# A change to a kernel

A Trainium2 kernel in raw Bass. Each change is traced through the code before it is run; then its result is given, and at the end why.

## The inputs

From the reference program:

~~~python
kernel_name = 'mk_sandwich_d1_jaxref_r8_205f3d'
~~~

The reference program's inputs, by name, type and shape:

~~~text
L0_attn_x: float32 [2, 1024, 128]
L0_attn_Wq: float32 [128, 128]
L0_attn_Wk: float32 [128, 128]
L0_attn_Wv: float32 [128, 256]
L0_attn_Wg: float32 [128, 256]
L0_attn_Wgk1: float32 [128, 16]
L0_attn_Wgk2: float32 [16, 128]
L0_attn_bgk2: float32 [128]
L0_attn_Wo: float32 [256, 128]
L0_attn_rms_w: float32 [64]
L0_ffn_wqkv: float32 [2, 128, 1536]
L0_ffn_q_scale: float32 [2, 64]
L0_ffn_k_scale: float32 [2, 64]
L0_ffn_wo: float32 [2, 512, 128]
L0_ffn_ln_g: float32 [2, 128]
L0_ffn_ln_b: float32 [2, 128]
L0_ffn_w1: float32 [2, 128, 682]
L0_ffn_b1: float32 [2, 682]
L0_ffn_w2: float32 [2, 341, 128]
L0_ffn_b2: float32 [2, 128]
~~~

## The kernel

This version passes the check below. Parts that the changes do not touch are left out, as marked.

~~~python
from contextlib import ExitStack
import concourse.bass as bass
from concourse import mybir
F32 = mybir.dt.float32
BF16 = mybir.dt.bfloat16
U32 = mybir.dt.uint32
ALU = mybir.AluOpType
ACT = mybir.ActivationFunctionType
AX = mybir.AxisListType
P = 128
EPS = 1e-5
LN2 = 0.6931471805599453
def wait(engine, semaphore, count):
    if isinstance(count, int) and count <= 0:
        return
    engine.wait_ge(semaphore, count)
def build_program(nc, x, Wq, Wk, Wv, Wg, Wgk1, Wgk2, bgk2, Wo, rms_w,
# ... lines 18 to 22 left out
    NP = TILES_PER_BATCH
# ... lines 24 to 40 left out
    with ctx:
        def sb(name, cols, dt=F32):
            return ctx.enter_context(nc.sbuf_tensor(name, [P, cols], dt))
        def sems(names):
            return {k: ctx.enter_context(nc.semaphore(k)) for k in names.split()}
# ... lines 46 to 96 left out
        probs = sb("probs", 2 * AH * P)
        gate_sig, kd_tok = probs[:, 0:VW], probs[:, VW:VW + 2 * PW]
        gk_soft, gk_min, logsig, cum = (probs[:, AH * P + i * PW:AH * P + (i + 1) * PW] for i in range(4))
        st_x = sb("st_x", 2 * B * 6)
        mv_x = sb("mv_x", 2 * B * 2)
        ln_x = sb("ln_x", 2 * B)
        rstd_x = sb("rstd_x", 2 * B)
        dlast = sb("dlast", 2 * B * 2)
        dec_q = sb("dec_q", PW)
        dec_k = sb("dec_k", PW)
        state = sb("state", 2 * 2 * B * GDV)
        u_0 = sb("u_0", B * GDV)
        u_1 = sb("u_1", B * GDV)
        o_ss = sb("o_ss", B * GH)
        o_ln = sb("o_ln", B * GH)
        o_r = sb("o_r", B * GH)
        st_y = sb("st_y", 2 * B * 6)
        mv_y = sb("mv_y", 2 * B * 2)
        ln_y = sb("ln_y", 2 * B)
        rstd_y = sb("rstd_y", 2 * B)
        yn = sb("yn", 2 * PW)
        st_f = sb("st_f", 2 * B * 6)
        mv_f = sb("mv_f", 2 * B * 2)
        ln_f = sb("ln_f", 2 * B)
        rstd_f = sb("rstd_f", 2 * B)
        h_t = sb("h_t", B * (T + 1))
        sq = sb("sq", 2 * INNER)
        ss = sb("ss", 2 * AH)
        ssc = sb("ssc", 2 * AH)
        ss_ln = sb("ss_ln", 2 * AH)
        inv = sb("inv", 2 * AH)
        rot1 = sb("rot1", 2 * INNER)
        rot2 = sb("rot2", 2 * INNER)
        qr = sb("qr", 2 * 2 * INNER)
        qk_t = sb("qk_t", 3 * 2 * INNER)
        VC = DH + 1
        v_cur = sb("v_cur", 2 * AH * VC)
        v_mix = sb("v_mix", 4 * AH * VC)
        neg_max = sb("neg_max", AH)
        probs_t = sb("probs_t", AH * P)
        row_rec = sb("row_rec", AH)
        o_n = sb("o_n", INNER)
        o_t = sb("o_t", INNER)
        hcat = sb("hcat", 4 * D)
        st_z = sb("st_z", 6)
        mv_z = sb("mv_z", 2)
        ln_z = sb("ln_z", 1)
        rstd_z = sb("rstd_z", 1)
        zn = sb("zn", 2 * P)
        st_o = sb("st_o", NT * 6)
        mv_o = sb("mv_o", NT * 2)
        ln_o = sb("ln_o", NT)
        rstd_o = sb("rstd_o", NT)
# ... lines 150 to 156 stand in the diff
            "gin_ready gexp_ready glog_ready gsig_ready gate_ready gk_done kabs_ready kexp_ready "
            "ksoft_ready gmin_ready logsig_ready cum_ready dlast_ready decq_ready deck_ready qg_ready kd_ready "
            "at_done half_done kdt_done atm_ready kdtok_ready kv_done u0_ready u1_ready s0_ready s1_ready intra_done go_done "
            "osq_ready oss_ready oln_ready or_ready og1_ready og2_ready ogt_done ogt_ready y_done y_stats y_aggr "
            "y_ln y_rstd yn_ready x1_ready f_stats f_aggr f_ln f_rstd xf_ready "
            "table_ready cos_ready xtr_done ht_ready qk_done rot_ready sq_ready ss_ready ssc_ready ssl_ready inv_ready "
            "add_ready qr_ready qkt_done qkt_ready v_done vcur_ready vlow_ready vup_ready sc_done max_ready sub_ready "
            "p_ready pt0_done pt1_done pt0_ready pt1_ready pv_done rec_ready on_ready ot_done ot_ready wo_done mid_ready "
            "z_stats z_aggr z_ln z_rstd half_ready zn_ready zt_done z_ready "
            "h1_done gelu_ready hid_ready h2_done ffn_ready sto_ready mvo_ready "
            "lno_ready rstdo_ready shifto_ready xo_ready xo_act_ready res_ready last_res_ready")
        def h_cols(n):
            at = (n % B) * (T + 1) + (n // B) * P
            return h_t[:, at:at + P]
        block = ctx.enter_context(nc.Block())
        def iterate(engine, step, first=-2, end=NT + 2, before={}):
            for k in range(first, end):
                if k in before:
                    before[k]()
                step(k, k % 2)
        def staged(fn, k, parity, lag, *args):
            n = k + lag
            if isinstance(n, int) and not 0 <= n < NT:
                return
            fn(n, (parity + lag) % 2, *args)
        def paired(fn, k, lag):
            if 0 <= k + lag < NP:
                fn(k + lag, (k + lag) % 2)
        def pair_of(buf, t):
            return buf[:, t * PW:(t + 1) * PW]
        HC = B * 2 * CH
        def head_at(b, h):
            return (b * 2 + h // 2) * CH
        def y_cols(t):
            return bank[7][:, HC:HC + B * D] if t == NP - 1 else bank[0][:, PW:PW + B * D]
        def both(first, lo, hi):
            return psum[:, first * 512:(first + 2) * 512].rearrange("p (i x) -> p i x", i=2)[:, :, lo:hi]
        NG, FB = NT // GROUP, GROUP * P
        LAST = NT - 1
        def block_banks(i):
            return ((1, 2), (6, 7), (4, 5), (1, 2))[i] if i < 4 else ((6, 7), (4, 5))[i % 2]
        def product_bank(g, half):
            return 7 if (g, half) == (NG - 1, 1) else 3
        def capped(count, most):
            return min(count, most) if isinstance(count, int) else count
        @block.sync
        def _(sp):
            xv = x_in[:, :].rearrange("p (n d) -> p n d", d=D)
            for b in range(B):
                sp.dma_start(xv[:, b, :], x[b, 0:P, :]).then_inc(d["d_x0"], 16)
            sp.dma_start(consts[:, 0:P], square_consts[:, 0:P]).then_inc(d["d_ident"], 16)
            sp.dma_start(wgk1_sb[:, :], Wgk1).then_inc(d["d_low"], 16)
            sp.dma_start(wgk2_sb[0:RANK, :], Wgk2).then_inc(d["d_low"], 16)
            sp.dma_start(columns[:, 0:1], bgk2.rearrange("(p a) -> p a", a=1)).then_inc(d["d_gcols"], 16)
            for b in range(B):
                sp.dma_start(xv[:, B + b, :], x[b, P:2 * P, :]).then_inc(d["d_x1"], 16)
            sp.dma_start(consts[:, P:4 * P], square_consts[:, P:4 * P]).then_inc(d["d_const"], 16)
            for b in range(B):
                sp.dma_start(xv[:, 2 * B + b:NT:B, :],
                             x[b, 2 * P:T, :].rearrange("(t p) d -> p t d", p=P)).then_inc(d["d_x2"], 16)
            sp.dma_start(wout_sb[:, :].rearrange("p (c n) -> p c n", c=2),
                         Wo.rearrange("(c p) n -> p c n", p=P)).then_inc(d["d_out_w"], 16)
            for h2 in range(P // GDV):
                sp.dma_start(columns[h2 * GDV:(h2 + 1) * GDV, 1:2],
                             rms_w.rearrange("(p a) -> p a", a=1)).then_inc(d["d_rms"], 16)
            sp.dma_start(consts[:, 4 * P:7 * P], square_consts[:, 4 * P:7 * P]).then_inc(d["d_masks"], 16)
            for l in range(DEPTH):
                for i, src in enumerate((q_scale, k_scale)):
                    sp.dma_start(scales[:, (l * 2 + i) * DH:(l * 2 + i + 1) * DH],
                                 src[l, :].partition_broadcast(P)).then_inc(d["d_scales"], 16)
            sp.dma_start(cos_base[:, :], rotary_cos).then_inc(d["d_tab"], 16)
            sp.dma_start(sin_base[:, :], rotary_sin).then_inc(d["d_tab"], 16)
            sp.dma_start(wqkv_sb[:, :].rearrange("p (l n) -> p l n", l=DEPTH),
                         wqkv.rearrange("l k n -> k l n")).then_inc(d["d_qkv"], 16)
            sp.dma_start(wo_sb[:, :].rearrange("p (l c n) -> p l c n", l=DEPTH, c=PAIRS),
                         wo.rearrange("l (c p) n -> p l c n", p=P)).then_inc(d["d_qkv"], 16)
            sp.dma_start(w1_sb[:, :].rearrange("p (l n) -> p l n", l=DEPTH),
                         w1.rearrange("l k n -> k l n")).then_inc(d["d_ffn"], 16)
            w2v = w2_sb[:, :].rearrange("p (l c n) -> p l c n", l=DEPTH, c=NJ)
            for l in range(DEPTH):
                sp.dma_start(w2v[:, l, 0:NJ - 1, :],
                             w2[l, 0:(NJ - 1) * P, :].rearrange("(c p) n -> p c n", p=P)).then_inc(d["d_ffn"], 16)
                sp.dma_start(w2v[0:ROWS[-1], l, NJ - 1, :], w2[l, (NJ - 1) * P:HID, :]).then_inc(d["d_ffn"], 16)
                sp.dma_start(w2v[ROWS[-1]:ROWS[-1] + 1, l, NJ - 1, :], b2[l:l + 1, :]).then_inc(d["d_ffn"], 16)
            with nc.allow_non_contiguous_dma(reason="per-partition columns of the small vectors"):
                sp.dma_start(columns[:, 4:4 + DEPTH], ln_g.rearrange("l p -> p l")).then_inc(d["d_cols"], 16)
                sp.dma_start(columns[:, 4 + DEPTH:4 + 2 * DEPTH],
                               ln_b.rearrange("l p -> p l")).then_inc(d["d_cols"], 16)
                for l in range(DEPTH):
                    for half in range(2):
                        at = B1_AT + (l * 2 + half) * NJ
                        sp.dma_start(columns[:, at:at + NJ - 1],
                                       b1[l, half * HID:half * HID + (NJ - 1) * P].rearrange("(j p) -> p j", p=P)
                                       ).then_inc(d["d_cols"], 16)
                        sp.dma_start(columns[0:ROWS[-1], at + NJ - 1:at + NJ],
                                       b1[l, half * HID + (NJ - 1) * P:(half + 1) * HID].rearrange("(p a) -> p a", a=1)
                                       ).then_inc(d["d_cols"], 16)
            for l in range(DEPTH):
                for n in range(NT):
                    N = NT * l + n
                    at = (n % 4) * D
# ... lines 258 to 268 stand in the diff
                for b in range(B):
                    t0 = g * GROUP // B
                    sp.dma_start(out[b, t0 * P:(t0 + GROUP // B) * P, :].rearrange("(t p) d -> p t d", p=P),
                                 ov[:, g * GROUP + b:(g + 1) * GROUP:B, :]).then_inc(d["d_out"], 16)
            for i in range(2):
                sp.wait_ge(s["last_res_ready"], i + 1)
                t0 = TILES_PER_BATCH - 2 + i
                sp.dma_start(out[:, t0 * P:(t0 + 1) * P, :].rearrange("b p d -> p b d"),
                             ov[:, t0 * B:(t0 + 1) * B, :]).then_inc(d["d_out"], 16)
            sp.wait_ge(d["d_out"], 16 * (B * (NG - 1) + 2))
        @block.gpsimd
        def _(pool):
            pool.memset(v_cur[:, :].rearrange("p (h e) -> p h e", e=VC)[:, :, DH:VC], 1.0)
            pool.memset(v_mix[:, 0:2 * AH * VC], 0.0)
            pool.memset(middle[:, 0:2 * D], 0.0)
            for slot in range(2):
                at = (slot * NJ + NJ - 1) * GROUP * P
                pool.memset(hid[:, at:at + GROUP * P], 1.0)
            for b in range(B):
                ins = pool.memset(h_t[:, b * (T + 1):b * (T + 1) + 1], 0.0)
            ins.then_inc(s["zero_pool"], 1)
            pool.wait_ge(s["zero_pool"], 1)
            TB = TILES_PER_BATCH // 4
            def table_part(l, i, base_table, table, ready):
                c = slice(i * TB * 2 * DH, (i + 1) * TB * 2 * DH)
                sc_b = scales[:, l * 2 * DH:(l + 1) * 2 * DH].unsqueeze(1).to_broadcast([P, TB, 2 * DH])
                pool.tensor_tensor(table[:, c].rearrange("p (t c) -> p t c", c=2 * DH),
                                   base_table[:, c].rearrange("p (t c) -> p t c", c=2 * DH), sc_b, ALU.mult
                                   ).then_inc(s[ready], 1)
            def cos_part(l, i):
                table_part(l, i, cos_base, cos_t, "cos_ready")
            def sin_part(l, i):
                table_part(l, i, sin_base, sin_t, "table_ready")
            def first_cos_part():
                pool.wait_ge(d["d_tab"], 2 * 16)
                pool.wait_ge(d["d_scales"], 2 * DEPTH * 16)
                cos_part(0, 0)
            def decay_log(t, par):
                wait(pool, s["gmin_ready"], t + 1)
                wait(pool, s["ksoft_ready"], t + 1)
                wait(pool, s["cum_ready"], t)
                pool.tensor_tensor(logsig[:, :], gk_min[:, :], gk_soft[:, :], ALU.subtract
                                   ).then_inc(s["logsig_ready"], 1)
            def normalise_x(t, par):
                wait(pool, s["x_rstd"], t + 1)
                wait(pool, s["xt_done"], t - 1)
                for b in range(B):
                    at = par * B + b
                    ins = pool.tensor_scalar(xn[:, at * P:(at + 1) * P], tile_of(x_in, t * B + b),
                                             mv_x[:, 2 * at:2 * at + 1], rstd_x[:, at:at + 1], ALU.subtract, ALU.mult)
                ins.then_inc(s["xn_ready"], 1)
            def decayed(o, u, par, c):
                pool.tensor_tensor(o.rearrange("p (b v) -> p b v", b=B), u[:, :].rearrange("p (b v) -> p b v", b=B),
                                   dlast[:, par * 2 * B + c:(par + 1) * 2 * B:2].unsqueeze(2).to_broadcast([P, B, GDV]),
# ... lines 323 to 368 left out
            for l in range(DEPTH):
# ... lines 370 to 411 left out
                def rstd_of_z(n):
# ... lines 413 to 429 left out
                for n in (NT - 2, NT - 1):
                    rstd_of_z(n)
# ... lines 432 to 438 left out
        def _(pe):
# ... lines 440 to 442 left out
            def combine_gate_weights():
                pe.wait_ge(d["d_ident"], 16)
                pe.wait_ge(d["d_low"], 2 * 16)
# ... lines 446 to 464 left out
            def project_qk(t, par):
# ... lines 466 to 469 left out
                if t == 0:
                    pe.wait_ge(d["d_qk"], 2 * 16)
                mm(b_qk[:, PW:2 * PW], wqk_sb[:, P:2 * P], a)
                mm(b_qk[:, 0:PW], wqk_sb[:, 0:P], a).then_inc(s["proj_done"], 1)
            def project_vg(t, par):
# ... lines 475 to 477 left out
                if t == 0:
                    pe.wait_ge(d["d_vg"], 2 * 16)
# ... lines 480 to 620 left out
            for l in range(DEPTH):
# ... lines 622 to 698 left out
                    ins.then_inc(s["sc_done"], 1)
                def transpose_probs(n, par):
                    N = base + n
                    for a in range(2):
                        wait(pe, s["p_ready"], 2 * N + a + 1)
                        for c in range(PAIRS):
                            at = (par * AH + a * PAIRS + c) * P
                            ins = pe.transpose(p_sc[:, a * 512 + c * P:a * 512 + (c + 1) * P], probs[:, at:at + P], ident)
                        ins.then_inc(s[("pt0_done", "pt1_done")[a]], 1)
                def weigh_values(n, par):
                    N = base + n
                    wait(pe, s["qkt_ready"], capped(N + 2, base + NT))
                    wait(pe, s["vcur_ready"], N + 1)
                    wait(pe, s["vlow_ready"], N + 1)
                    wait(pe, s["vup_ready"], base + max(n - 1, 0))
                    for a in range(2):
                        wait(pe, s[("pt0_ready", "pt1_ready")[a]], N + 1)
                        for c in range(PAIRS):
                            for w in range(2):
                                v = ((n % 4) if w == 0 else par) * AH + 2 * c + a
                                at = (a * PAIRS + c) * P + w * W
                                ins = mm(p_turn[w * W:(w + 1) * W, a * 512 + c * VC:a * 512 + (c + 1) * VC],
                                         probs_t[:, at:at + W], (v_mix, v_cur)[w][:, v * VC:(v + 1) * VC])
                    ins.then_inc(s["pv_done"], 1)
                def transpose_o(n, par):
                    N = base + n
                    wait(pe, s["on_ready"], N + 1)
                    wait(pe, s["vcur_ready"], capped(N + 2, base + NT))
                    wait(pe, s["ot_ready"], N)
                    for c in range(PAIRS):
                        ins = pe.transpose(p_vo[:, c * P:(c + 1) * P], o_n[:, c * P:(c + 1) * P], ident)
                    ins.then_inc(s["ot_done"], 1)
                def project_o(n, par):
                    N = base + n
                    wait(pe, s["ot_ready"], N + 1)
                    wait(pe, s["ht_ready"], capped(N + 5, base + NT))
                    wait(pe, s["z_ready"], N - 2 if n < NT - 1 else N - 1)
                    wait(pe, s["mid_ready"], N)
                    for c in range(PAIRS):
                        ins = mm(p_mix[:, P:2 * P], o_t[:, c * P:(c + 1) * P], wo_sb[:, (l * PAIRS + c) * D:(l * PAIRS + c + 1) * D],
                                 start=(c == 0), stop=(c == PAIRS - 1))
                    ins.then_inc(s["wo_done"], 1)
                def transpose_z(n, par):
                    N = base + n
                    wait(pe, s["zn_ready"], N + 1)
                    wait(pe, s["mid_ready"], base + min(n + 3 if n < NT - 3 else n + 2, NT))
                    wait(pe, s["ht_ready"], capped(N + 7, base + NT))
                    wait(pe, s["z_ready"], N)
                    pe.transpose(p_mix[:, 3 * P:4 * P], zn[:, par * P:(par + 1) * P], ident).then_inc(s["zt_done"], 1)
                def attn_step(k, par, scored=True):
                    if scored:
                        staged(scores, k, par, 0)
                    staged(transpose_in, k, par, 3)
# ... lines 752 to 762 stand in the diff
                        transpose_z(last - 2, (last - 2) % 2)
                        if l == 0:
                            pe.wait_ge(d["d_ffn"], 16 * 7)
                        pe.wait_ge(s["rot_ready"], base + NT)
                        pe.wait_ge(s["sq_ready"], base + NT)
                    def second_block():
                        transpose_o(last, last % 2)
                        pe.wait_ge(s["pt0_ready"], base + NT)
                        pe.wait_ge(s["pt1_ready"], base + NT)
                    def third_block():
                        project_o(last, last % 2)
                        pe.wait_ge(s["on_ready"], base + NT)
                    feed_forward(l, (0, 1), {(0, 0): (first_block,), (0, 1): (second_block,), (0, 2): (third_block,),
                                             (1, 0): (lambda: transpose_z(last - 1, (last - 1) % 2),),
                                             (1, 2): (lambda: transpose_z(last, last % 2),)})
                def enter():
                    if l == 0:
                        pe.wait_ge(s["zero_pool"], 1)
                        pe.wait_ge(d["d_qkv"], 32)
                        pe.wait_ge(s["yn_ready"], NP - 1)
                    transpose_in(0, 0)
                def enter_on():
                    project_qk(0, 0)
                    transpose_in(1, 1)
                if l:
                    feed_forward(l - 1, range(2, NG), {(NG - 2, 1): (enter,), (NG - 2, 2): (enter_on,)})
                    project_qk(1, 1)
                    hidden_products(l - 1, NG - 1, 0)
                    transpose_qk(0, 0)
                    hidden_products(l - 1, NG - 1, 1)
                    transpose_in(2, 0)
                else:
                    enter()
                    enter_on()
                    gla_transpose_o(NP - 1, (NP - 1) % 2)
                    gla_project_out(NP - 1, (NP - 1) % 2)
                if l:
                    scores(0, 0)
                    project_v(0, 0)
                    iterate(pe, lambda k, par: attn_step(k, par, k > 0), first=0, end=NT)
                else:
                    iterate(pe, attn_step, first=-1, end=NT)
                drain()
            feed_forward(DEPTH - 1, range(2, NG), {})
            last_products(DEPTH - 1)
        @block.scalar
        def _(act):
            act.dma_start(wqk_sb[:, 0:P], Wq).then_inc(d["d_qk"], 16)
            act.dma_start(wqk_sb[:, P:2 * P], Wk).then_inc(d["d_qk"], 16)
            act.dma_start(wvg_sb[:, 0:GV], Wv).then_inc(d["d_vg"], 16)
            act.dma_start(wvg_sb[:, GV:2 * GV], Wg).then_inc(d["d_vg"], 16)
            act.preload_act_table_set("natural_log_exp_and_others")
            b_xg, b_qk, b_vg = bank[0][:, 0:PW], bank[1], psum[:, 1024:2048]
            def scale_out_weights():
                act.wait_ge(d["d_out_w"], 16)
                act.wait_ge(d["d_rms"], 2 * 16)
# ... lines 819 to 852 left out
            def decay_abs(t, par):
                if t == 0:
                    act.wait_ge(d["d_gcols"], 16)
# ... lines 856 to 957 left out
            act.wait_ge(d["d_cols"], 10 * 16)
            for l in range(DEPTH):
# ... lines 960 to 983 left out
                    act.activation(inv[:, :], ss_ln[:, :], ACT.Exp, scale=-0.5, bias=norm_bias_col
                                   ).then_inc(s["inv_ready"], 1)
                def copy_qk_t(n, par):
                    N = base + n
                    wait(act, s["qkt_done"], N + 1)
                    wait(act, s["sc_done"], N)
                    at = n % 3 * 2 * INNER
                    act.activation(qk_t[:, at:at + 2 * INNER], p_turn[:, :], ACT.Copy).then_inc(s["qkt_ready"], 1)
                def exponentials(n, par, a):
                    N = base + n
                    wait(act, s["sub_ready"], 2 * N + a + 1)
                    p = probs[:, par * AH * P + a * 512:par * AH * P + (a + 1) * 512]
                    act.activation(p, p, ACT.Exp).then_inc(s["p_ready"], 1)
                def copy_probs_t(n, par):
                    N = base + n
                    wait(act, s["pv_done"], N)
                    for a in range(2):
                        wait(act, s[("pt0_done", "pt1_done")[a]], N + 1)
                        act.activation(probs_t[:, a * 512:(a + 1) * 512], p_sc[:, a * 512:(a + 1) * 512], ACT.Copy
                                       ).then_inc(s[("pt0_ready", "pt1_ready")[a]], 1)
                def copy_o_t(n, par):
                    N = base + n
                    wait(act, s["ot_done"], N + 1)
                    wait(act, s["wo_done"], N)
                    act.activation(o_t[:, :], p_vo[:, :], ACT.Copy).then_inc(s["ot_ready"], 1)
                def copy_v_cur(n, par):
                    N = base + n
                    wait(act, s["v_done"], N + 1)
                    wait(act, s["pv_done"], N - 1)
                    wait(act, s["vlow_ready"], N - 1)
                    wait(act, s["vup_ready"], N - 1)
                    o = v_cur[:, par * AH * VC:(par + 1) * AH * VC].rearrange("p (h e) -> p h e", e=VC)
                    act.activation(o[:, :, 0:DH], p_vo[:, :].rearrange("p (h e) -> p h e", e=DH), ACT.Copy
                                   ).then_inc(s["vcur_ready"], 1)
                def ln_of_z(n, par):
                    N = base + n
                    wait(act, s["z_aggr"], N + 1)
                    act.activation(ln_z[:, :], mv_z[:, 1:2], ACT.Ln, bias=eps_col).then_inc(s["z_ln"], 1)
                def rstd_of_z(n, par):
                    N = base + n
                    wait(act, s["z_ln"], N + 1)
                    wait(act, s["zn_ready"], N)
                    act.activation(rstd_z[:, :], ln_z[:, :], ACT.Exp, scale=-0.5).then_inc(s["z_rstd"], 1)
                def copy_z_t(n, par):
                    N = base + n
                    wait(act, s["zt_done"], N + 1)
                    act.activation(z_t[:, bass.ds(n * P, P)], p_mix[:, 3 * P:4 * P], ACT.Identity,
                                   bias=lnb_col[l], scale=lng_col[l]).then_inc(s["z_ready"], 1)
                def attn_step(k, par):
                    staged(ln_of_squares, k, par, 1)
                    staged(inverse_norms, k, par, 1)
                    staged(copy_o_t, k, par, -1)
                    if k + 3 > 1:
# ... lines 1037 to 1048 stand in the diff
                    copy_z_t(last - 2, (last - 2) % 2)
                    act.preload_act_table_set("gelu_and_others")
                    feed_forward(l, (0, 1), {(0, 1): (lambda: copy_o_t(last, last % 2),),
                                             (1, 0): (lambda: copy_z_t(last - 1, (last - 1) % 2),),
                                             (1, 2): (lambda: copy_z_t(last, last % 2),)})
                if l:
                    feed_forward(l - 1, range(2, NG), {(NG - 2, 1): (lambda: copy_h_t(0, 0),), (NG - 1, 0): (lambda: copy_h_t(1, 1),),
                                                       (NG - 1, 2): (lambda: squares(0, 0),)})
                    act.preload_act_table_set("natural_log_exp_and_others")
                    ln_of_squares(0, 0)
                    inverse_norms(0, 0)
                    squares(1, 1)
                    copy_qk_t(0, 0)
                    copy_h_t(2, 0)
                    ln_of_squares(1, 1)
                    inverse_norms(1, 1)
                    copy_v_cur(0, 0)
                    copy_h_t(3, 1)
                    exponentials(0, 0, 0)
                    exponentials(0, 0, 1)
                    copy_qk_t(1, 1)
                    copy_probs_t(0, 0)
                    squares(2, 0)
                    copy_v_cur(1, 1)
                else:
                    last = NP - 1
                    for stage, n in ((copy_h_t, 0), (gla_o_t, last), (ln_of_f, last - 1), (rstd_of_f, last - 1),
                                     (copy_h_t, 1), (squares, 0), (ln_of_y, last),
                                     (rstd_of_y, last), (ln_of_f, last), (rstd_of_f, last)):
                        stage(n, n % 2)
                iterate(act, attn_step, first=1 if l else -1, end=NT)
                drain()
            feed_forward(DEPTH - 1, range(2, NG), {})
            act.preload_act_table_set("natural_log_exp_and_others")
            bounds = [0] + list(range(NT - GROUP, NT + 1, 2))
            for i, (n0, n1) in enumerate(zip(bounds, bounds[1:])):
                act.wait_ge(s["mvo_ready"], n1)
                act.activation(ln_o[:, n0:n1], mv_o[:, 2 * n0 + 1:2 * n1:2], ACT.Ln, bias=eps_col
                               ).then_inc(s["lno_ready"], 1)
                act.wait_ge(s["lno_ready"], i + 1)
                act.activation(rstd_o[:, n0:n1], ln_o[:, n0:n1], ACT.Exp, scale=-0.5).then_inc(s["rstdo_ready"], 1)
                if i == 0:
                    act.wait_ge(s["shifto_ready"], 1)
                    for n in range(ON_ACT, NT - GROUP):
                        act.activation(tile_of(xo, n), tile_of(stream[DEPTH], n), ACT.Identity,
                                       bias=shift_o[:, n:n + 1], scale=rstd_o[:, n:n + 1]
                                       ).then_inc(s["xo_act_ready"], 1)
        @block.vector
        def _(dve):
            dve.memset(eps_col, EPS).then_inc(s["col_consts"], 1)
            dve.memset(norm_bias_col, 15 * LN2).then_inc(s["col_consts"], 1)
            dve.memset(half_power, -0.5).then_inc(s["half_ready"], 1)
            dve.memset(state[:, 0:B * GDV], 0.0).then_inc(s["zero_state"], 1)
# ... lines 1102 to 1113 left out
            def stats_x(t, par):
                if t < 3:
                    dve.wait_ge(d[("d_x0", "d_x1", "d_x2")[t]], 16 * B)
# ... lines 1117 to 1122 left out
            def decay_min(t, par):
                if t == 0:
                    dve.wait_ge(d["d_gcols"], 16)
# ... lines 1126 to 1130 left out
            def decay_cumulate(t, par):
                if t == 0:
                    dve.wait_ge(d["d_const"], 16)
# ... lines 1134 to 1235 left out
            def cast_consts():
                dve.wait_ge(d["d_ident"], 16)
                dve.wait_ge(d["d_masks"], 16)
# ... lines 1239 to 1289 left out
            dve.wait_ge(d["d_cols"], 10 * 16)
            dve.wait_ge(s["zero_pool"], 1)
            for l in range(DEPTH):
                base = NT * l
                def rotate(n, par):
# ... lines 1295 to 1298 left out
                    wait(dve, s["add_ready"], N)
                    x = p_qk[:, :].rearrange("p (i h e) -> p i h e", i=2, e=DH)
                    for table, o in ((cos_t, rot1), (sin_t, rot2)):
                        tab = table[:, (n // B) * 2 * DH:(n // B + 1) * 2 * DH].rearrange("p (i e) -> p i e", i=2)
                        ins = dve.tensor_tensor(o[:, :].rearrange("p (i h e) -> p i h e", i=2, e=DH), x,
                                                tab.unsqueeze(2).to_broadcast([P, 2, AH, DH]), ALU.mult)
                    ins.then_inc(s["rot_ready"], 1)
                def sum_squares(n, par):
                    N = base + n
                    wait(dve, s["sq_ready"], N + 1)
                    wait(dve, s["ssc_ready"], N)
                    dve.tensor_reduce(ss[:, :], sq[:, :].rearrange("p (h e) -> p h e", e=DH), AX.X, ALU.add
                                      ).then_inc(s["ss_ready"], 1)
                def bound_squares(n, par):
                    N = base + n
                    wait(dve, s["ss_ready"], N + 1)
                    wait(dve, s["ssl_ready"], N)
                    dve.tensor_scalar(ssc[:, :], ss[:, :], 1e-24, None, ALU.max).then_inc(s["ssc_ready"], 1)
                def heads_of(buf, a, at=0):
                    return buf[:, at + a * 512:at + (a + 1) * 512].rearrange("p (c k) -> p c k", k=P)
                def row_max(n, par, a):
                    N = base + n
                    wait(dve, s["sc_done"], N + 1)
                    wait(dve, s["sub_ready"], 2 * (N - 1) + a + 1)
                    dve.tensor_reduce(neg_max[:, a * PAIRS:(a + 1) * PAIRS], heads_of(p_sc, a), AX.X, ALU.max, negate=True
                                      ).then_inc(s["max_ready"], 1)
                def subtract_max(n, par, a):
                    N = base + n
                    wait(dve, s["max_ready"], 2 * N + a + 1)
                    wait(dve, s["pt1_done"], N - 1)
                    dve.tensor_tensor(heads_of(probs, a, par * AH * P), heads_of(p_sc, a),
                                      neg_max[:, a * PAIRS:(a + 1) * PAIRS].unsqueeze(2).to_broadcast([P, PAIRS, P]), ALU.add
                                      ).then_inc(s["sub_ready"], 1)
                def weighed(at, cols):
                    t = p_turn[:, :].rearrange("p (a x) -> p a x", a=2)[:, :, 0:PAIRS * VC]
                    return t.rearrange("p a (c e) -> p a c e", e=VC)[:, :, :, at:at + cols]
                def row_reciprocals(n, par):
                    N = base + n
                    wait(dve, s["pv_done"], N + 1)
                    wait(dve, s["on_ready"], N)
                    dve.reciprocal(row_rec[:, :].rearrange("p (a c e) -> p a c e", a=2, e=1), weighed(DH, 1)
                                   ).then_inc(s["rec_ready"], 1)
                def normalise_o(n, par):
                    N = base + n
                    wait(dve, s["rec_ready"], N + 1)
                    wait(dve, s["ot_done"], N)
                    dve.tensor_tensor(o_n[:, :].rearrange("p (c a e) -> p a c e", a=2, e=DH), weighed(0, DH),
                                      row_rec[:, :].rearrange("p (a c) -> p a c", a=2).unsqueeze(3)
                                      .to_broadcast([P, 2, PAIRS, DH]), ALU.mult).then_inc(s["on_ready"], 1)
                def add_attention(n, par):
                    N = base + n
                    wait(dve, s["wo_done"], N + 1)
                    dve.tensor_tensor(middle[:, bass.ds((n + 2) * D, D)], p_mix[:, P:2 * P], tile_of(stream[l], n),
# ... lines 1352 to 1358 stand in the diff
                    N = base + n
                    wait(dve, s["z_stats"], N + 1)
                    wait(dve, s["zn_ready"], N)
                    dve.bn_aggr(mv_z[:, :], st_z[:, :]).then_inc(s["z_aggr"], 1)
                def normalise_z(n, par):
                    N = base + n
                    wait(dve, s["z_rstd"], N + 1)
                    wait(dve, s["zt_done"], N - 1)
# ... lines 1367 to 1384 stand in the diff
                    wait(dve, s["z_aggr"], N + 1)
                    wait(dve, s["z_rstd"], N)
                    dve.tensor_scalar(ln_z[:, :], mv_z[:, 1:2], EPS, None, ALU.add).then_inc(s["z_ln"], 1)
                def normalised(n):
                    for stage in (stats_z, aggregate_z, variance_z, normalise_z):
                        stage(n, n % 2)
# ... lines 1391 to 1398 stand in the diff
                    feed_forward(l - 1, range(2, NG), {(NG - 1, 0): (lambda: rotate(0, 0),),
                                                       (NG - 1, 2): (lambda: sum_squares(0, 0), lambda: bound_squares(0, 0))})
                    rotate(1, 1)
                    add_ffn(l - 1, NG - 1, 0)
                    add_ffn(l - 1, NG - 1, 1)
                    sum_squares(1, 1)
                    bound_squares(1, 1)
                else:
                    last = NP - 1
                    for stage, n in ((rotate, 0), (stats_y, last), (aggregate_y, last), (normalise_y, last),
                                     (sum_squares, 0), (bound_squares, 0), (stats_f, last), (aggregate_f, last)):
                        stage(n, n % 2)
                iterate(dve, attn_step, first=0 if l else -1, end=NT)
                drain()
            feed_forward(DEPTH - 1, range(2, NG), {})
            out_of_first_groups()
            add_ffn(DEPTH - 1, NG - 1, 0)
            add_ffn(DEPTH - 1, NG - 1, 1)
            for n in range(NT - GROUP, NT, 2):
                normalise_out(n)
                dve.wait_ge(s["xo_ready"], (ON_ACT + n - (NT - GROUP)) // 2 + 1)
                c = slice(n * D, (n + 2) * D)
                dve.tensor_tensor(res[:, c], xo[:, c], x_attn[:, c], ALU.add).then_inc(s["last_res_ready"], 1)
def square_constants():
    import numpy as np
    i = np.arange(128)
    ident = (i[:, None] == i[None, :])
    q = i[:, None] % 64
    k = i[None, :] % 64
    second = i[None, :] >= 64
    low = np.float32(-1e30)
    mask_b = np.where(np.where(second, k <= q, k >= q), np.float32(0), low)
    mask_a = np.where(np.where(second, k >= q, k <= q), np.float32(0), low)
    mask_a0 = np.where(~second & (k <= q), np.float32(0), low)
    causal = i[:, None] % 64 <= i[None, :] % 64
    keep = np.broadcast_to(i[None, :] % 64 != 0, (128, 128))
    return np.concatenate([np.asarray(a, np.float32) for a in
                           (ident, causal, keep, keep, mask_a, mask_b, mask_a0)], axis=1)
def rotary_tables(n, dh, window, qk_scale):
    import numpy as np
    half = np.arange(0, dh, 2, dtype=np.float32)
    freq = (np.float32(1.0) / np.power(np.float32(10000.0), half / np.float32(dh))).astype(np.float32)
    t = np.arange(n, dtype=np.float32)
    f = (t[:, None] * freq[None, :]).astype(np.float32).astype(np.float64)
    f = np.concatenate([f, f], axis=-1)
    base = ((half + np.float32(0.4 * dh)) / np.float32(1.4 * dh)).astype(np.float64)
    power = (t - n // 2).astype(np.float64) / (window // 2)
    sc = base[None, :] ** power[:, None]
    sc = np.concatenate([sc, sc], axis=-1)
    sign = np.where(np.arange(dh) < dh // 2, 1.0, -1.0)
    tabs = []
    for g in (np.cos(f), np.sin(f) * sign):
        both = np.stack([g * sc * qk_scale, g / sc], axis=1)
# ... lines 1452 to 1472 left out
~~~

## The check

Each version is built for the chip and then run in the instruction-level simulator with its race detector on. The run must end, and the outputs must be finite and agree with the reference within bounds. A version can fail by a data race, a semaphore race, a deadlock, NaN or inf, wrong values, a read of memory that it has not written, or a refusal by the build. The simulator fills memory that was never written with NaN and refuses most reads of bytes that still belong to an earlier tile. The race detector takes semaphore waits and drains, with what follows from them, as order. Queue order serves between TensorE's matmuls and transposes, except in the row-tile case below; on another engine it does not order a compute instruction's write after an earlier compute instruction's read, whatever the distance. It also counts as data races, when nothing orders them, two engines on one PSUM bank and 32-partition quadrant, reads included; two matmuls from different row tiles of one tiling mode into one bank and quadrant; and two Pool instructions in which different Q7 cores both read or both write the same 16 partitions, the cores being counted from each operand's start partition. A wait on an engine's compute instruction covers its earlier compute instructions. Most reads of SBUF or PSUM bytes last written under another tensor's name are refused, padding included.

## Change 1, to the kernel above

~~~diff
--- before.py
+++ after.py
@@ -150,7 +150,7 @@
         shift_o = sb("shift_o", NT)
         ON_ACT = 6
         xo, res = x_in, stream[DEPTH - 1]
-        d = sems("d_ident d_const d_masks d_x0 d_x1 d_x2 d_low d_qk d_vg d_out_w d_gcols d_rms d_qkv d_cols d_scales d_tab d_ffn d_half d_out")
+        d = sems("d_ident d_const d_masks d_x0 d_x1 d_x2 d_low d_qk d_vg d_out_w d_gcols d_rms d_qkv d_cols d_scales d_tab d_ffn d_even d_odd d_out")
         s = sems(
             "zero_state zero_scores zero_pool cast_consts col_consts w1t_done w1t_ready wgk_done wgk_ready wout_ready "
             "x_stats x_aggr x_ln x_rstd xn_ready xt_done xnt_ready vg_done proj_done v_ready "
@@ -258,11 +258,11 @@
                     sp.wait_ge(s["mid_ready"], N + 1)
                     wait(sp, s["zn_ready"], N - 3)
                     sp.dma_start(hcat[:, at:at + D // 2], middle[:, (n + 2) * D:(n + 2) * D + D // 2]
-                                 ).then_inc(d["d_half"], 16)
+                                 ).then_inc(d[("d_even", "d_odd")[n % 2]], 16)
                     sp.dma_start(hcat[1:P, at + D // 2:at + D], middle[0:P - 1, (n + 2) * D + D // 2:(n + 3) * D]
-                                 ).then_inc(d["d_half"], 16)
+                                 ).then_inc(d[("d_even", "d_odd")[n % 2]], 16)
                     sp.dma_start(hcat[0:1, at + D // 2:at + D], middle[P - 1:P, n * D + D // 2:(n + 1) * D]
-                                 ).then_inc(d["d_half"], 16)
+                                 ).then_inc(d[("d_even", "d_odd")[n % 2]], 16)
             ov = res[:, :].rearrange("p (n d) -> p n d", d=D)
             for g in range(NG - 1):
                 sp.wait_ge(s["res_ready"], g + 1)
@@ -752,11 +752,11 @@
                     staged(transpose_o, k, par, -1)
                     staged(project_qk, k, par, 2)
                     staged(transpose_qk, k, par, 1)
+                    staged(transpose_probs, k, par, 0)
                     staged(project_o, k, par, -1)
-                    staged(transpose_probs, k, par, 0)
                     staged(project_v, k, par, 1)
+                    staged(weigh_values, k, par, 0)
                     staged(transpose_z, k, par, -3)
-                    staged(weigh_values, k, par, 0)
                 def drain():
                     last = NT - 1
                     def first_block():
@@ -1037,12 +1037,12 @@
                         staged(copy_h_t, k, par, 3)
                     staged(exponentials, k, par, 0, 0)
                     staged(exponentials, k, par, 0, 1)
-                    staged(ln_of_z, k, par, -2)
-                    staged(rstd_of_z, k, par, -2)
                     staged(copy_qk_t, k, par, 1)
                     staged(copy_probs_t, k, par, 0)
                     staged(squares, k, par, 2)
                     staged(copy_v_cur, k, par, 1)
+                    staged(ln_of_z, k, par, -2)
+                    staged(rstd_of_z, k, par, -2)
                     staged(copy_z_t, k, par, -3)
                 def drain():
                     last = NT - 1
@@ -1352,7 +1352,7 @@
                                       ALU.add).then_inc(s["mid_ready"], 1)
                 def stats_z(n, par):
                     N = base + n
-                    wait(dve, d["d_half"], 48 * (N + 1))
+                    wait(dve, d[("d_even", "d_odd")[n % 2]], 48 * (N // 2 + 1))
                     wait(dve, s["z_aggr"], N)
                     dve.bn_stats(st_z[:, :], hcat[:, n % 4 * P:(n % 4 + 1) * P]).then_inc(s["z_stats"], 1)
                 def aggregate_z(n, par):
@@ -1367,18 +1367,18 @@
                     dve.tensor_scalar(zn[:, par * P:(par + 1) * P], hcat[:, n % 4 * P:(n % 4 + 1) * P], mv_z[:, 0:1],
                                       rstd_z[:, :], ALU.subtract, ALU.mult).then_inc(s["zn_ready"], 1)
                 def attn_step(k, par):
-                    staged(row_reciprocals, k, par, -1)
                     staged(normalise_o, k, par, -1)
                     staged(row_max, k, par, 0, 0)
+                    staged(row_max, k, par, 0, 1)
                     staged(subtract_max, k, par, 0, 0)
-                    staged(row_max, k, par, 0, 1)
                     staged(subtract_max, k, par, 0, 1)
+                    staged(rotate, k, par, 2)
+                    staged(add_attention, k, par, -1)
+                    staged(normalise_z, k, par, -3)
                     staged(stats_z, k, par, -2)
                     staged(aggregate_z, k, par, -2)
-                    staged(rotate, k, par, 2)
-                    staged(normalise_z, k, par, -2)
-                    staged(add_attention, k, par, -1)
                     staged(sum_squares, k, par, 2)
+                    staged(row_reciprocals, k, par, 0)
                     staged(bound_squares, k, par, 2)
                 def variance_z(n, par):
                     N = base + n
@@ -1391,8 +1391,8 @@
                 def drain():
                     last = NT - 1
                     def last_outputs():
-                        row_reciprocals(last, last % 2)
                         normalise_o(last, last % 2)
+                        normalise_z(last - 2, (last - 2) % 2)
                     feed_forward(l, (0, 1), {(0, 0): (last_outputs,), (0, 1): (lambda: normalised(last - 1),),
                                              (0, 2): (lambda: add_attention(last, last % 2),), (1, 1): (lambda: normalised(last),)})
                 if l:
~~~

### Trace

1. Hunks in order.
 - `sems`: name `d_half` replaced by `d_even`, `d_odd`.
 - SP: the three hcat DMAs of tile n increment `d_even` or `d_odd` by the parity of n.
 - PE `attn_step`: `transpose_probs` (p_sc) moves ahead of `project_o` (p_mix), and `weigh_values` (p_turn) ahead of `transpose_z` (p_mix).
 - ACT `attn_step`: `ln_of_z` and `rstd_of_z` (ln_z, rstd_z) move after `copy_v_cur`.
 - DVE `stats_z`: waits on the parity semaphore with `48 * (N // 2 + 1)`.
 - DVE `attn_step`: `row_reciprocals` lag -1 to 0; both `row_max` before the subtractions; `normalise_z` lag -2 to -3; `add_attention` ahead of `stats_z`.
 - DVE drain: `row_reciprocals(last)` dropped, `normalise_z(last - 2)` added.

2. Semaphore counts. Tile n posts 3 × 16 = 48. With NT even, as GROUP and the `range(NT - GROUP, NT, 2)` pairing suggest, N and n share parity. N=0 waits 48 on even, N=1 waits 48 on odd, N=2 waits 96 on even. In layer 1, n=0 waits 48*(NT/2+1), after NT/2 even tiles of layer 0. The counts fit.

3. Can a later DMA help to meet that wait? For N the next user of the same semaphore is N+2, issued after `sp.wait_ge(s["mid_ready"], N + 3)`. That needs `add_attention(n+2)`, on DVE step n+3, while `stats_z(n)` sits in step n+2. DVE passes its wait first, so DMA N+2 cannot add early. DMA N+1 can now be in flight, since `add_attention(k-1)` precedes `stats_z(k-2)`, but it counts on the other semaphore. With a single semaphore, the DMA page's warning about two in-flight DMAs filling one count would bite; the split answers it. In the drain, `stats_z(last-1)` at (0,1) precedes `add_attention(last)` at (0,2).

4. hcat has four slots. DMA N waits `zn_ready` at N-3, so `normalise_z` of tile N-4 is done. With lag -3 that tile was normalised on DVE step n-1, before `add_attention(n)` in step n+1. Neither an overwrite nor a stall arises.

5. The z chain, step k=10 of a middle trip. DVE runs `add_attention(9)`, `normalise_z(7)`, `stats_z(8)`, `aggregate_z(8)`. `normalise_z(7)` waits z_rstd 8, from ACT `rstd_of_z(7)` at the end of ACT step 9. `aggregate_z(8)` waits zn_ready 8, just incremented, so mv_z is free. ACT `ln_of_z(8)` waits z_aggr 9. Its overwrite of ln_z comes after `rstd_of_z(7)` read it: aggregate waits for zn 8, whose producer waited for z_rstd 8. `rstd_of_z(8)` waits zn_ready 8, so rstd_z is free. PE `transpose_z(7)` waits zn_ready 8, and `copy_z_t(7)` waits zt_done 8. zn uses n's parity: `staged` gives (0 - 3) % 2 = 1 for n=7, and zt_done 6 frees that slot.

6. p_mix is shared in one bank. `project_o(9)` waits ht_ready 14, z_ready 7 and mid_ready 9. `copy_h_t(13)` is in ACT step 10 and `copy_z_t(6)` in ACT step 9. DVE then reads in `add_attention(9)`. `transpose_z(7)` waits mid_ready 10, which is that read. So no PE write meets the DVE read, and ACT's reads of the bank are finished. `transpose_in` lies in omitted lines and is untouched.

7. Softmax reorder. `row_max` a=0 and a=1 wait sub_ready 2(N-1)+1 and 2(N-1)+2, met by the previous tile. `subtract_max` a waits max_ready 2N+a+1, and increments come in engine order. `transpose_probs` for a=0 writes p_sc's first bank only after p_ready 2N+1, which follows subtraction 0; DVE's remaining reads are then in the second bank.

8. `row_reciprocals(k)` at lag 0. It waits pv_done k+1 and on_ready k; `normalise_o(k-1)` is first in the same step, so row_rec is free. It reads p_turn after `weigh_values(k)`, which itself waited qkt_ready k+2, ACT's last read. The next p_turn writer, `transpose_qk(k+2)`, is in omitted lines; it must already let `normalise_o(k)` read the same banks, and that read waits rec_ready.

9. Could the new wait close a cycle? Step k: PE runs `transpose_probs(k)`, needing subtraction and exponentials, both ahead on DVE and ACT. Then `project_o(k-1)` needs `copy_o_t(k-1)`, early on ACT. `project_v(k+1)`, then `weigh_values(k)`, need copy_qk_t(k+1), copy_probs_t(k) and `copy_v_cur(k)` from ACT step k-1. DVE before `row_reciprocals(k)` needs `project_qk(k+2)`, `project_o(k-1)`, `squares(k+2)` and hcat DMA k-2. None waits on `bound_squares(k+2)` in the printed lines. ACT's late `ln_of_z(k-2)` needs only `aggregate_z(k-2)`. The producers of vlow_ready and vup_ready are in omitted Pool lines; their order there cannot be checked.

10. Ends. Layer 0 starts at k=-1, where `row_reciprocals` is skipped. Layer 1: DVE starts at k=0 with `row_reciprocals(0)`, on_ready base from the drain; ACT's prologue covers step 0. At k=NT-1 `row_reciprocals(last)`, `normalise_z(last-3)` and `aggregate_z(last-2)` run. So the drain needs `normalise_o(last)` and `normalise_z(last-2)`, which it has. `normalised(last-1)` then finds zn_ready at last-1, and `variance_z` waits z_rstd N, keeping z_ln and ln_z ordered between ACT and DVE.

11. Does `last_outputs` at (0,0) come early enough? ACT runs `copy_z_t(last - 2)` before any gelu, and it depends on PE `first_block`, hence on `normalise_z(last-2)`. If DVE ran its hook after consuming a gelu of block (0,0), that would be a cycle. `feed_forward` is omitted. PE's hooks guard banks, as `second_block` waits pt0_ready before banks (6,7), so they precede their block; the same convention on DVE keeps this free. That is support, not proof.

12. Names. No printed line still uses `d["d_half"]`; `half_ready` is another semaphore in `s`. This takes one more semaphore of the 256 on the core, of which some are reserved. No operand changed.

13. Weighing. No race, count error or missing stage appears. The riskiest new access is the hcat read in `stats_z` with the next tile's DMAs in flight, closed by `d[("d_even", "d_odd")[n % 2]], 48 * (N // 2 + 1)`. The residual risk is a deadlock through the unseen hook position in `feed_forward` or Pool order. The forecast is a pass.

Verdict before the run: it passes the check (chance of passing: 84 in 100).

### Result

The version passed the check.

## Why change 1 passed

A near version failed with a semaphore race:

~~~text
SemaphoreRace: SP (I-97) increments semaphore 117:d_half from 48 to 64 and is not ordered after DVE (I-7678)'s wait for it >= 48, which can be met by SP (I-93) (incremented it to 16), SP (I-94) (incremented it to 32), SP (I-95) (incremented it to 48) and also by SP (I-94) (incremented it to 32), SP (I-95) (incremented it to 48) and this update: on hardware the wait may pass after either.
~~~

From that version to this one:

~~~diff
--- before.py
+++ after.py
@@ -151,5 +151,5 @@
         ON_ACT = 6
         xo, res = x_in, stream[DEPTH - 1]
-        d = sems("d_ident d_const d_masks d_x0 d_x1 d_x2 d_low d_qk d_vg d_out_w d_gcols d_rms d_qkv d_cols d_scales d_tab d_ffn d_half d_out")
+        d = sems("d_ident d_const d_masks d_x0 d_x1 d_x2 d_low d_qk d_vg d_out_w d_gcols d_rms d_qkv d_cols d_scales d_tab d_ffn d_even d_odd d_out")
         s = sems(
             "zero_state zero_scores zero_pool cast_consts col_consts w1t_done w1t_ready wgk_done wgk_ready wout_ready "
@@ -259,9 +259,9 @@
                     wait(sp, s["zn_ready"], N - 3)
                     sp.dma_start(hcat[:, at:at + D // 2], middle[:, (n + 2) * D:(n + 2) * D + D // 2]
-                                 ).then_inc(d["d_half"], 16)
+                                 ).then_inc(d[("d_even", "d_odd")[n % 2]], 16)
                     sp.dma_start(hcat[1:P, at + D // 2:at + D], middle[0:P - 1, (n + 2) * D + D // 2:(n + 3) * D]
-                                 ).then_inc(d["d_half"], 16)
+                                 ).then_inc(d[("d_even", "d_odd")[n % 2]], 16)
                     sp.dma_start(hcat[0:1, at + D // 2:at + D], middle[P - 1:P, n * D + D // 2:(n + 1) * D]
-                                 ).then_inc(d["d_half"], 16)
+                                 ).then_inc(d[("d_even", "d_odd")[n % 2]], 16)
             ov = res[:, :].rearrange("p (n d) -> p n d", d=D)
             for g in range(NG - 1):
@@ -1353,5 +1353,5 @@
                 def stats_z(n, par):
                     N = base + n
-                    wait(dve, d["d_half"], 48 * (N + 1))
+                    wait(dve, d[("d_even", "d_odd")[n % 2]], 48 * (N // 2 + 1))
                     wait(dve, s["z_aggr"], N)
                     dve.bn_stats(st_z[:, :], hcat[:, n % 4 * P:(n % 4 + 1) * P]).then_inc(s["z_stats"], 1)
~~~

The weak place is the reorder on DVE: `add_attention` at lag -1 now runs before `stats_z` at lag -2. `add_attention` of tile n+1 raises `mid_ready`, which releases SP's DMAs for tile n+1 while DVE has not yet passed its wait for tile n.

With one semaphore, tile 1's first DMA can add 16 before tile 0's three have all landed. The near version's message shows this: SP (I-97) takes `d_half` from 48 to 64 and is not ordered after the wait for >= 48, which I-94, I-95 and I-97 could also meet. I-93 to I-95 are likely tile 0's three DMAs, I-97 tile 1's first and DVE (I-7678) `stats_z(0)`. The DMA page states the same rule: one semaphore per in-flight slot.

Here `d[("d_even", "d_odd")[n % 2]]` sends tile n+1 to the other semaphore, and the wait becomes `48 * (N // 2 + 1)`. The next user of the same semaphore is tile n+2. SP issues it after `mid_ready` N+3, which `add_attention(n+2)` raises one DVE step after `stats_z(n)`. Two semaphores therefore suffice. In the older order `stats_z` came before `add_attention` in the step, which kept tile n+1's DMAs behind the wait.

On a chip. No chip run of this version is shown, and a pass in the simulator leaves that open.

The trace in hindsight. The forecast was right. Step 3 decided it: it found that tile N+1's DMAs can be in flight at the wait, that one semaphore would fail, and that tile N+2 is held behind `mid_ready`.

Step 6 holds on a recount: at lag -3, `copy_z_t(6)` is in ACT step 9, and the "z_ready 7" of `project_o(9)` is 9 - 2 = 7.

Steps 2, 8, 9 and 11 leaned on left-out lines: NT's parity, `transpose_qk`, the Pool producers and `feed_forward`. The pass settles for the simulator the doubts about the hook position and Pool order that step 13 kept open.

To carry over. When a reorder lets the next tile's DMAs be issued before the consumer has passed its wait for the current tile, check that the tiles in flight use separate semaphores and that the next user of the same one is ordered after that wait or after the increments that the wait counts.
